# Paged windowed attention with rotary embedding, output projection and low-rank adapter layers

A Trainium2 kernel in raw Bass, and a series of changes to it. Each change is traced through the code, then its result is given.

The kernel first makes the keys and values of 16 tiles of 128 new tokens: the tensor engine multiplies into `gb[0]` and `gb[1]` in turn, the scalar, vector and Pool engines normalise and rotate, and the sync engine stores the rows to the DRAM buffer `newkv`. It then walks 16 tiles of two batches each; Pool gathers cached and new rows into `kv_s`, and the tensor, vector and scalar engines compute masked scores, exponentials and weighted values. The output projection, the residual and three adapter layers run one tile behind the attention, and the result leaves through the single buffer `xo`. Each engine has its own instruction stream, and explicit counting semaphores order them. The loops over tiles are hardware loops, so the thresholds of the waits are computed from the loop register, in the attention part by the class `Tile`.

## The inputs

The reference program's inputs, by name, type and shape:

~~~text
x: float32 [32, 64, 512]
itok_Bx257_0_4111: int32 [32, 257]
itok_B_37_3939: int32 [32]
itok_B_0_7: int32 [32]
itok_B_0_3: int32 [32]
itok_B_0_6: int32 [32]
L0_cond_Wq: float32 [512, 512]
L0_cond_Wk: float32 [256, 512]
L0_cond_Wv: float32 [256, 512]
L0_cond_Wo: float32 [512, 512]
L0_cond_q_norm_scale: float32 [64]
L0_cond_k_norm_scale: float32 [64]
L0_cond_k_blocks: float32 [4112, 4, 16, 64]
L0_cond_v_blocks: float32 [4112, 4, 16, 64]
L1_cond_weights: float32 [8, 64, 64]
L2_cond_W_base: float32 [512, 512]
L2_cond_Wt: float32 [512, 512]
L2_cond_A: float32 [4, 16, 512]
L2_cond_B_w: float32 [4, 512, 16]
L2_cond_Wp: float32 [512, 512]
L2_cond_scaling: float32 [4]
L3_cond_W: float32 [512, 512]
L3_cond_A: float32 [8, 16, 512]
L3_cond_Bm: float32 [8, 512, 16]
L3_cond_scalings: float32 [8]
~~~

## The kernel

This version passes the check below. Parts that the changes do not touch are left out, as marked.

~~~python
import concourse.bass as bass
from concourse import mybir
from contextlib import ExitStack
import numpy as np
NB, NT, D = 32, 64, 512
G, HD = 4, 64
BLOCK, WINDOW, NSLOT = 16, 256, 257
NPOOL = 16 * NSLOT
TILES = NB // 2
C = D // 128
WS = 21
NW = 5
WK = WS * BLOCK
CH = 3
KP = WK // CH
SP_ = KP // BLOCK
NE2, NE3, RANK = 4, 8, 16
NONE = 4096
NEG = 1.0e30
_WIDTHS = [("ident", 128), ("diff", WK), ("negc", WK), ("inv", 32), ("tpos", 1), ("e2", 1), ("e3", 1),
           ("slots", NSLOT), ("win", WS), ("order", NW * NW * NB), ("toff", NW * BLOCK), ("code", 1), ("off", 1),
           ("spread", SP_ * KP), ("ones", NB)]
# ... lines 23 to 26 left out
NCONST = _at
def constants():
    t = np.zeros((128, NCONST), np.float32)
    def put(name, a):
        c, w = CONST[name]
        t[:a.shape[0], c:c + w] = a.reshape(a.shape[0], w)
# ... lines 33 to 53 left out
class Tile:
    def __init__(self, j, c):
        self.j, self.c = j, c
    def n(self, per, plus):
        return self.j * (2 * per) + (per * self.c + plus)
    def part(self, u):
        return 2 * self.c + u
    def b(self, u, per, plus):
        return self.j * (4 * per) + (per * self.part(u) + plus)
    def ring(self, u):
        q, r = divmod(self.part(u), 4)
        return r, self.j * 48 + 48 * (q + 1)
def after(eng, sem, value):
    if not isinstance(value, int) or value > 0:
        eng.wait_ge(sem, value)
def build(nc, xt, xtok, kvrows, wkv, wq, wo, qs, ks, w1, wb, wt, a2t, b2t, wpt, s2, w3, a3t, b3t, s3,
          table, kvl, subj, ad2, ad3, const, out):
    f32, i32 = mybir.dt.float32, mybir.dt.int32
    ALU, ACT, AX = mybir.AluOpType, mybir.ActivationFunctionType, mybir.AxisListType.X
    ctx = ExitStack()
    with ctx:
        def sb(name, shape, dt=f32):
            return ctx.enter_context(nc.sbuf_tensor(name, shape, dt))
        def sem(name):
            return ctx.enter_context(nc.semaphore(name))
        newkv = nc.dram_tensor("newkv", [NB * NT, 2 * G * HD], f32).ap()
        newkv_t = newkv.rearrange("(n p) f -> n p f", p=128)
        cst = sb("cst", [128, NCONST])
        def con(name, rows=128):
            c, w = CONST[name]
            return cst[0:rows, c:c + w]
# ... lines 85 to 169 left out
        gb = [ctx.enter_context(nc.psum_tensor(f"gb{i}", [128, 512], f32)) for i in range(2)]
        sbk = [ctx.enter_context(nc.psum_tensor(f"sbk{i}", [128, 512], f32)) for i in range(2)]
        tb = [ctx.enter_context(nc.psum_tensor(f"tb{i}", [128, 512], f32)) for i in range(2)]
        ob = [ctx.enter_context(nc.psum_tensor(f"ob{i}", [128, 512], f32)) for i in range(2)]
        names = """l_const l_table l_kv l_scale l_wkv l_wq l_wo l_wb l_w3 l_up l_ad
            set_dve zeroed tab_ready sin_done
            blkd_ready blkrow_mm same_ready later_ready lose_mm wcode_ready win_mm rows_ready idx_mm idx_ready
            down_mm down_ev up_mm up_ev w_ident
            ka_mm ka_sq ka_ss ka_ms ka_rstd ka_n ka_t2 ka_rot ka_v
            q_mm q_sq q_ss q_ms q_rstd q_n q_t2 q_rot qt_mm qz_ready l_xq
            kt_mm kt_ev s_mm mask_band mask_start mask_ready negs_ready exp_done rinv_ready prob_ready
            pt_mm pt_ev pv_mm ot_ev idx_copied
            wo_mm x1_ready l_xtok l_subj l_w1 w1i_ready l1_mm x2_ready z2_mm z2_ready x3_mm x3_ready
            z3_mm z3_ready out_mm xo_ready stored""".split()
        S = {n: sem(n) for n in names}
        l_xt = [sem(f"l_xt{i}") for i in range(4)]
        kv_stored = [sem(f"kv_stored{i}") for i in range(2)]
        kv_old = [sem(f"kv_old{i}") for i in range(4)]
        kv_new = [sem(f"kv_new{i}") for i in range(4)]
        block = ctx.enter_context(nc.Block())
        def wait_alone(eng, *waits):
            waits = [(sem, v if isinstance(v, int) else eng.snap(eng.to_reg(v)))
                     for sem, v in waits if not isinstance(v, int) or v > 0]
            if waits:
                eng.wait_ge(S["l_const"], 16)
                for sem, v in waits:
                    eng.wait_ge(sem, v)
        HALF_A = TILES // 2
        @block.sync
        def _(sp):
            def load_xt(n, i):
                sp.dma_start(xt_s[i][:], xt[n]).then_inc(l_xt[i], 16)
            load_xt(0, 0)
            for c in range(C):
                sp.dma_start(wkv_s[:, c], wkv[:, c]).then_inc(S["l_wkv"], 16)
            for i in range(1, 4):
                load_xt(i, i)
            for w, src in (("q", qs), ("k", ks)):
                sp.dma_start(nscale[w][:], src.partition_broadcast(128)).then_inc(S["l_scale"], 16)
            sp.dma_start(wt_s, wt).then_inc(S["l_up"], 16)
            sp.dma_start(a2_s[:], a2t).then_inc(S["l_up"], 16)
            sp.dma_start(wpt_s, wpt).then_inc(S["l_up"], 16)
            sp.dma_start(b2_s[:], b2t).then_inc(S["l_up"], 16)
            def store_kv(n, i):
                sp.wait_ge(S["ka_rot"], n + 1)
                sp.wait_ge(S["ka_v"], n + 1)
                sp.dma_start(newkv_t[n], kvo[i][:]).then_inc(kv_stored[i], 16)
            sp.dma_start(wq_s[:], wq).then_inc(S["l_wq"], 16)
            sp.dma_start(wo_s[:], wo).then_inc(S["l_wo"], 16)
            sp.dma_start(wb_s[:], wb).then_inc(S["l_wb"], 16)
            sp.dma_start(w3_s[:], w3).then_inc(S["l_w3"], 16)
            sp.dma_start(a3_s[:], a3t).then_inc(S["l_w3"], 16)
            sp.dma_start(b3_s[:], b3t).then_inc(S["l_w3"], 16)
            with sp.Fori(0, TILES // 4 - 1) as j:
                for i in range(4):
                    sp.wait_ge(S["ka_mm"], j * 4 + (i + 1))
                    load_xt(j * 4 + (i + 4), i)
                    store_kv(j * 4 + i, i % 2)
            for n in range(TILES - 4, TILES):
                store_kv(n, n % 2)
            def load_xq(n, before):
                after(sp, S["q_mm"], before)
                sp.dma_start(xt_s[0][:], xt[n]).then_inc(S["l_xq"], 16)
            def tile(t, first, last):
                if not last:
                    load_xq(t.n(1, 1), t.n(1, 1))
                after(sp, S["x1_ready"], t.n(1, 0))
                sp.dma_start(xtok_s[:], xtok[t.n(1, 0)]).then_inc(S["l_xtok"], 16)
                sp.dma_start(subj_s[:], subj[t.n(1, 0)]).then_inc(S["l_subj"], 16)
                after(sp, S["w1i_ready"], t.n(1, 0))
                wait_alone(sp, (S["l_subj"], t.n(16, 16)))
                for u in range(2):
                    s = sp.value_load(subj_s[0:1, u:u + 1], min_val=0, max_val=7)
                    sp.dma_start(w1raw[64 * u:64 * u + 64, 64 * u:64 * u + 64], w1[s]).then_inc(S["l_w1"], 16)
                if not first:
                    sp.wait_ge(S["xo_ready"], t.n(1, 0))
                    sp.dma_start(out[t.n(1, -1)], xo[:]).then_inc(S["stored"], 16)
            sp.wait_ge(S["ka_mm"], TILES)
            load_xq(0, 0)
            sp.wait_ge(S["zeroed"], 1)
            tile(Tile(0, 0), True, False)
            with sp.Fori(0, TILES // 2 - 1) as j:
                for c in (1, 2):
                    tile(Tile(j, c), False, False)
            tile(Tile(TILES // 2 - 1, 1), False, True)
            sp.wait_ge(S["xo_ready"], TILES)
            sp.dma_start(out[TILES - 1], xo[:]).then_inc(S["stored"], 16)
            sp.wait_ge(S["stored"], 16 * (TILES + 1))
        @block.gpsimd
        def _(pool):
            nc.gpsimd.dma_start(tab_i[:], table).then_inc(S["l_table"], 16)
            nc.gpsimd.dma_start(kvc[:, 0:1], kvl.rearrange("(b a) -> b a", a=1)).then_inc(S["l_table"], 16)
            nc.gpsimd.memset(half[:], -0.5)
            nc.gpsimd.memset(qz[:], 0.0)
            nc.gpsimd.memset(up2[:], 0.0)
            nc.gpsimd.memset(z2m[:], 0.0)
            nc.gpsimd.memset(w1raw[:], 0.0).then_inc(S["zeroed"], 1)
            pool.wait_ge(S["zeroed"], 1)
            def rstd(w, h, ready, done, value):
                pool.wait_ge(S[ready], value)
                nc.gpsimd.tensor_tensor(nr[w]["rstd"][:], nr[w]["ms"][:], half[:, 0:h], ALU.pow).then_inc(S[done], 1)
            with pool.Fori(0, TILES) as i:
                rstd("k", 4, "ka_ms", "ka_rstd", i + 1)
            for name, w in (("l_wb", wb_s), ("l_w3", w3_s)):
# ... lines 274 to 278 left out
            def copy_index(t, u, k):
                i = (t.part(u) + k) % 2
                n = t.b(u, 1, k)
                src = idx_all[:, n:n + 1, :] if isinstance(n, int) else idx_all[:, bass.ds(n, 1), :]
                nc.gpsimd.tensor_copy(idx_b[i][:], src.rearrange("p a k -> p (a k)")).then_inc(S["idx_copied"], 1)
            def gather(t, u, k, new):
                r, done = t.ring(u + k)
                i = (t.part(u) + k) % 2
                for c in range(CH):
                    nc.gpsimd.indirect_dma_start(
                        kv_s[r][:, c, :], None, newkv if new else kvrows,
                        bass.IndirectOffsetOnAxis(ap=idx_b[i][:, new * CH + c:new * CH + c + 1], axis=0),
                        bounds_check=(NB * NT if new else NPOOL * BLOCK) - 1, oob_is_err=False,
                    ).then_inc((kv_new if new else kv_old)[r], 16)
            def lay_over(t, u, k):
                r, done = t.ring(u + k)
                wait_alone(pool, (kv_old[r], done))
                gather(t, u, k, 1)
            def norm(t, u, k):
                i = (t.part(u) + k) % 2
                for g in range(G):
                    wait_alone(pool, (S["rinv_ready"], t.b(u, 2, 2 * k + g // 2 + 1)))
                    nc.gpsimd.tensor_scalar(prob[i][:, g, :], prob[i][:, g, :], rinv[i][:, g:g + 1], 1.0,
                                            ALU.mult, ALU.mult).then_inc(S["prob_ready"], 1)
            def w1_ident(t):
                pool.wait_ge(S["l_w1"], t.n(32, 32))
                after(pool, S["l1_mm"], t.n(1, 0))
                nc.gpsimd.tensor_tensor(w1i[:], w1raw[:], ident, ALU.add).then_inc(S["w1i_ready"], 1)
# ... lines 307 to 328 left out
            for i in range(2):
                pool.wait_ge(kv_stored[i], 16 * TILES // 2)
            for k in range(2):
                lay_over(t0, 0, k)
# ... lines 333 to 339 left out
            slot(t0, 1, NB - 2)
            with pool.Fori(0, TILES // 2 - 2) as j:
                for c in (1, 2):
                    for u in range(2):
# ... lines 344 to 348 left out
        def _(act):
            act.dma_start(kvb[:], kvl.partition_broadcast(128)).then_inc(S["l_kv"], 16)
            act.dma_start(cst[:], const).then_inc(S["l_const"], 16)
            for d, s in ((scl2[0:64], s2), (scl3[:], s3), (idx2[:], ad2.partition_broadcast(128)),
                         (idx3[:], ad3.partition_broadcast(128))):
                act.dma_start(d, s).then_inc(S["l_ad"], 16)
            act.wait_ge(S["tab_ready"], 1)
            nc.scalar.activation(sinx[:], rest[:], ACT.Sin)
            nc.scalar.activation(cosx[:], turns[:], ACT.Sin).then_inc(S["sin_done"], 1)
            def key_tile(n, i, free):
                act.wait_ge(S["ka_mm"], n + 1)
                after(act, S["ka_ss"], n)
                nc.scalar.activation(nr["k"]["sq"][:], gb[i][:, 0:256].rearrange("p (g d) -> p g d", g=G),
                                     ACT.Square).then_inc(S["ka_sq"], 1)
                after(act, kv_stored[i], free)
                nc.scalar.activation(kvo[i][:, 256:512], gb[i][:, 256:512], ACT.Copy).then_inc(S["ka_v"], 1)
            for n in range(2):
                key_tile(n, n % 2, 0)
            with act.Fori(1, TILES // 2) as j:
                for i in range(2):
                    key_tile(j * 2 + i, i, j * 16)
            act.wait_ge(S["down_mm"], 1)
            nc.scalar.activation(down2[:], ob[0][:, 0:C * 64].rearrange("p (c r) -> p c r", c=C), ACT.Copy).then_inc(S["down_ev"], 1)
            act.wait_ge(S["zeroed"], 1)
            act.wait_ge(S["up_mm"], 1)
            nc.scalar.activation(up2[0:64, :], ob[1][0:64, :], ACT.Copy).then_inc(S["up_ev"], 1)
            def square(n):
                act.wait_ge(S["q_mm"], n)
                nc.scalar.activation(nr["q"]["sq"][:], gb[0][:].rearrange("p (h d) -> p h d", h=8),
                                     ACT.Square).then_inc(S["q_sq"], 1)
            def queries(n, used):
                act.wait_ge(S["qt_mm"], n)
                after(act, S["s_mm"], used)
                for h in range(2):
                    nc.scalar.activation(qz[64 * h:64 * h + 64, h], gb[1][64 * h:64 * h + 64, :],
                                         ACT.Copy).then_inc(S["qz_ready"], 1)
            def exps(t, u, k, g):
                i = (t.part(u) + k) % 2
                act.wait_ge(S["negs_ready"], t.b(u, 4, 4 * k + g + 1))
                after(act, S["pt_mm"], t.b(u, 4, 4 * (k - 2) + g + 1))
                nc.scalar.activation(prob[i][:, g, :], neg_s[:, g, :], ACT.Exp, bias=negmax[:, g:g + 1], scale=-1.0,
                                     accum_out=psum_p[i][:, g:g + 1]).then_inc(S["exp_done"], 1)
            def probs_t(t, u, g):
                act.wait_ge(S["pt_mm"], t.b(u, 4, g + 1))
                after(act, S["pv_mm"], t.b(u, 2, g // 2 - 1))
                nc.scalar.activation(pt_s[g][:], tb[g % 2][0:KP, 0:CH * 128].rearrange("p (c q) -> p c q", c=CH),
                                     ACT.Copy).then_inc(S["pt_ev"], 1)
            def attn_out(t, u):
                act.wait_ge(S["pv_mm"], t.b(u, 2, 2))
                after(act, S["wo_mm"], t.n(1, 0))
                nc.scalar.activation(ot_s[:, :, 64 * u:64 * u + 64],
                                     ob[u][:, 0:256].rearrange("p (k t) -> p k t", k=4), ACT.Copy).then_inc(S["ot_ev"], 1)
            def evac(src, dst, ready, value, done):
                act.wait_ge(S[ready], value)
                nc.scalar.activation(dst, src, ACT.Copy).then_inc(S[done], 1)
            def layer1(t):
                evac(gb[1][:].rearrange("p (c t) -> p c t", c=C), x2t[:], "l1_mm", t.n(1, 0), "x2_ready")
            def layer2(t):
                evac(gb[1][:].rearrange("p (c t) -> p c t", c=C), x3t[:], "x3_mm", t.n(1, 0), "x3_ready")
            def layer3(t):
                act.wait_ge(S["out_mm"], t.n(1, 0))
                act.wait_ge(S["stored"], t.n(16, 0))
                nc.scalar.activation(xo[:], gb[0][:], ACT.Copy).then_inc(S["xo_ready"], 1)
            def tile(t, first, last):
                exps(t, 0, 1, 0)
                exps(t, 0, 1, 1)
                probs_t(t, 0, 0)
                probs_t(t, 0, 1)
                exps(t, 0, 1, 2)
                if not first:
                    layer1(t)
                exps(t, 0, 1, 3)
                probs_t(t, 0, 2)
                probs_t(t, 0, 3)
                attn_out(t, 0)
                if not first:
                    layer2(t)
                if not last:
                    square(t.n(1, 2))
                if not first:
                    layer3(t)
                if not last:
                    queries(t.n(1, 2), t.b(1, 4, 4))
                for g in range(4):
                    probs_t(t, 1, g)
                if not last:
                    for g in range(3):
                        exps(t, 1, 1, g)
                attn_out(t, 1)
                if not last:
                    exps(t, 1, 1, 3)
            act.sem_inc(S["stored"], 16)
            square(1)
            queries(1, 0)
            for g in range(G):
                exps(Tile(0, 0), 0, 0, g)
            tile(Tile(0, 0), True, False)
            with act.Fori(0, TILES // 2 - 1) as j:
                for c in (1, 2):
                    tile(Tile(j, c), False, False)
            tile(Tile(TILES // 2 - 1, 1), False, True)
            end = Tile(TILES // 2, 0)
            layer1(end)
            layer2(end)
            layer3(end)
        @block.vector
        def _(dve):
            n_set = [0]
            def link(ins):
                n_set[0] += 1
                ins.then_inc(S["set_dve"], 1)
                dve.wait_ge(S["set_dve"], n_set[0])
            V = nc.vector
            dve.wait_ge(S["l_kv"], 16)
            V.tensor_scalar(kvi[:], kvb[:], 4, None, ALU.arith_shift_right)
            V.tensor_copy(pos[0:64, :], kvb[0:64].rearrange("p (n u) -> p n u", u=2)[:, :, 0])
            link(V.tensor_copy(pos[64:128, :], kvb[64:128].rearrange("p (n u) -> p n u", u=2)[:, :, 1]))
            link(V.tensor_copy(k0f[:], kvi[:]))
            V.tensor_copy(r0f[:], kvb[:])
            dve.wait_ge(S["l_const"], 16)
            link(V.tensor_scalar(pos[:], pos[:], con("tpos"), None, ALU.add))
            V.scalar_tensor_tensor(r0f[:], k0f[:], -16.0, r0f[:], ALU.mult, ALU.add)
            inv = con("inv").unsqueeze(1).to_broadcast([128, TILES, 32])
            link(V.tensor_tensor(ang[:], pos[:].unsqueeze(2).to_broadcast([128, TILES, 32]), inv, ALU.mult))
            MAGIC = 1.5 * 2.0 ** 23
            link(V.tensor_scalar(turns[:], ang[:], float(1.0 / (2.0 * np.pi)), MAGIC, ALU.mult, ALU.add))
            link(V.tensor_scalar(turns[:], turns[:], -MAGIC, None, ALU.add))
            c1 = 6.28125
            c2 = float(np.float32(np.round((2 * np.pi - c1) * 2.0 ** 22) / 2.0 ** 22))
            c3 = float(np.float32(2 * np.pi - c1 - c2))
            link(V.scalar_tensor_tensor(rest[:], turns[:], -c1, ang[:], ALU.mult, ALU.add))
            link(V.scalar_tensor_tensor(rest[:], turns[:], -c2, rest[:], ALU.mult, ALU.add))
            link(V.scalar_tensor_tensor(rest[:], turns[:], -c3, rest[:], ALU.mult, ALU.add))
            link(V.tensor_scalar(rest[:], rest[:], 3.1415925, -3.1415925, ALU.min, ALU.max))
            link(V.scalar_tensor_tensor(turns[:], rest[:], -1.0, rest[:], ALU.mult, ALU.max))
            V.tensor_scalar(turns[:], turns[:], -1.0, float(np.pi / 2), ALU.mult, ALU.add).then_inc(S["tab_ready"], 1)
            V.tensor_scalar(band[:], r0f[:], 2.0, WINDOW + 1.0, ALU.mult, ALU.add)
            V.tensor_scalar(start[:], k0f[:], -160000.0, 2555000.0, ALU.mult, ALU.add)
            link(V.tensor_scalar(limit[:], r0f[:], -1.0, -WINDOW - 0.5, ALU.mult, ALU.add))
            V.scalar_tensor_tensor(limit[:], r0f[:], 0.5, limit[:], ALU.add, ALU.mult)
            dve.wait_ge(S["l_ad"], 64)
            V.tensor_scalar(pick2[0:64], idx2[0:64], con("e2", 64), scl2[0:64], ALU.is_equal, ALU.mult)
            V.tensor_scalar(pick3[:], idx3[:], con("e3"), scl3[:], ALU.is_equal, ALU.mult)
            dve.wait_ge(S["l_scale"], 32)
            V.tensor_scalar(nscale["q"][:], nscale["q"][:], 1.0, None, ALU.add)
            link(V.tensor_scalar(nscale["k"][:], nscale["k"][:], 1.0, None, ALU.add))
            dve.wait_ge(S["sin_done"], 1)
            for w in ("k", "q"):
# ... lines 497 to 501 left out
                last = V.tensor_copy(nr[w]["ss"][:, 0:1], nscale[w][:, 0:1])
                link(last)
                link(V.tensor_scalar(sintab[w][:, :, 0:32], sintab[w][:, :, 0:32], -1.0, None, ALU.mult))
            def norm_rotate(w, h, src, dst, tab, names, value, gate=None, between=None):
                sq_d, ss_d, ms_d, rstd_d, n_d, t2_d, rot_d = names
                k = nr[w]
                dve.wait_ge(S[sq_d], value)
                V.reduce_sum(k["ss"][:], k["sq"][:], AX).then_inc(S[ss_d], 1)
                dve.wait_ge(S[ss_d], value)
                V.tensor_scalar(k["ms"][:], k["ss"][:], 1.0 / HD, 1e-6, ALU.mult, ALU.add).then_inc(S[ms_d], 1)
                if between:
                    between()
                if w == "k":
                    dve.wait_ge(S["ka_v"], value)
                dve.wait_ge(S[rstd_d], value)
                V.tensor_tensor(k["n"][:], src, k["rstd"][:].unsqueeze(2).to_broadcast([128, h, 64]),
                                ALU.mult).then_inc(S[n_d], 1)
                cos, sin = (x[w][:, tab:tab + 1, :] if isinstance(tab, int) else x[w][:, bass.ds(tab, 1), :] for x in (costab, sintab))
                dve.wait_ge(S[n_d], value)
                V.tensor_tensor(k["t1"][:], k["n"][:], cos.to_broadcast([128, h, 64]), ALU.mult)
                V.tensor_tensor(k["t2"][:, :, 0:32], k["n"][:, :, 32:64], sin[:, :, 0:32].to_broadcast([128, h, 32]), ALU.mult)
                V.tensor_tensor(k["t2"][:, :, 32:64], k["n"][:, :, 0:32], sin[:, :, 32:64].to_broadcast([128, h, 32]),
                                ALU.mult).then_inc(S[t2_d], 1)
                if gate:
                    gate()
                dve.wait_ge(S[t2_d], value)
                V.tensor_tensor(dst, k["t1"][:], k["t2"][:], ALU.add).then_inc(S[rot_d], 1)
            KN = ("ka_sq", "ka_ss", "ka_ms", "ka_rstd", "ka_n", "ka_t2", "ka_rot")
            QN = ("q_sq", "q_ss", "q_ms", "q_rstd", "q_n", "q_t2", "q_rot")
            def key_tile(n, i, free):
                norm_rotate("k", 4, gb[i][:, 0:256].rearrange("p (g d) -> p g d", g=G),
                            kvo[i][:, 0:256].rearrange("p (g d) -> p g d", g=G), n, KN, n + 1,
                            gate=lambda: after(dve, kv_stored[i], free))
            for n in range(2):
                key_tile(n, n, 0)
            with dve.Fori(1, HALF_A // 2) as j:
                for i in range(2):
                    key_tile(j * 2 + i, i, j * 16)
            dve.wait_ge(S["l_table"], 32)
            V.tensor_copy(tab_f[:], tab_i[:])
            link(V.tensor_scalar(kvc[:, 1:2], kvc[:, 0:1], 4, None, ALU.arith_shift_right))
            V.tensor_copy(kvcf[:, 1:2], kvc[:, 0:1])
            link(V.tensor_copy(kvcf[:, 0:1], kvc[:, 1:2]))
            V.scalar_tensor_tensor(kvcf[:, 1:2], kvcf[:, 0:1], -16.0, kvcf[:, 1:2], ALU.mult, ALU.add)
            link(V.tensor_scalar(want[:], con("win", NB), kvcf[:, 0:1], None, ALU.add))
            for s in range(WS):
                link(V.scalar_tensor_tensor(hit[:], con("slots", NB), want[:, s:s + 1], tab_f[:], ALU.is_equal, ALU.mult,
                                            accum_out=blk[:, s:s + 1]))
            V.tensor_tensor(blkd[:], blk[:].unsqueeze(2).to_broadcast([NB, WS, NB]),
                            con("ident", NB)[:, 0:NB].unsqueeze(1).to_broadcast([NB, WS, NB]), ALU.mult).then_inc(S["blkd_ready"], 1)
            link(V.tensor_scalar(wt_tok[:], con("toff", NB), kvcf[:, 1:2], None, ALU.subtract))
            V.tensor_scalar(code[:], wt_tok[:], con("code", NB), None, ALU.add)
            link(V.tensor_scalar(wt_ge[:], wt_tok[:], 0.0, None, ALU.is_ge))
            link(V.scalar_tensor_tensor(cover[:], wt_tok[:], float(NT), wt_ge[:], ALU.is_lt, ALU.mult))
            dve.wait_ge(S["blkrow_mm"], 1)
            HW = WS * NB // 2
            brow = blkrow[:].rearrange("p s b -> p (s b)")
            for i in range(2):
                last = V.tensor_copy(brow[:, HW * i:HW * i + HW], sbk[i][0:NB, 0:HW])
            link(last)
            for j in range(NW):
                last = V.tensor_scalar(same[:, j, :], brow, blk[:, WS - NW + j:WS - NW + j + 1], None, ALU.is_equal)
            last.then_inc(S["same_ready"], 1)
            dve.wait_ge(S["same_ready"], 1)
            V.tensor_tensor(later[:], same[:, :, (WS - NW) * NB:], con("order", NB).rearrange("p (j e) -> p j e", j=NW),
                            ALU.mult).then_inc(S["later_ready"], 1)
            link(V.tensor_scalar(rows[:, 0, :], brow[0:BLOCK], float(BLOCK), con("off", BLOCK), ALU.mult, ALU.add))
            dve.wait_ge(S["lose_mm"], 1)
            link(V.scalar_tensor_tensor(wins[:], tb[0][0:NB, 0:NW * BLOCK], 0.0, cover[:], ALU.is_equal, ALU.mult))
            V.tensor_tensor(wcode[:], wins[:], code[:], ALU.mult).then_inc(S["wcode_ready"], 1)
            dve.wait_ge(S["win_mm"], 1)
            for i in range(2):
                w = sbk[i][0:BLOCK, 0:HW]
                link(V.tensor_scalar(none[:, HW * i:HW * i + HW], w, 0.0, float(NONE), ALU.is_equal, ALU.mult))
                last = V.scalar_tensor_tensor(rows[:, 1, HW * i:HW * i + HW], w, -1.0, none[:, HW * i:HW * i + HW], ALU.add, ALU.add)
            last.then_inc(S["rows_ready"], 1)
            dve.wait_ge(S["idx_mm"], 1)
            V.tensor_copy(idx_all[:], tb[1][0:KP, 0:2 * CH * NB].rearrange("p (k b) -> p b k", b=NB)).then_inc(S["idx_ready"], 1)
            with dve.Fori(HALF_A // 2, TILES // 2) as j:
                for i in range(2):
                    key_tile(j * 2 + i, i, j * 16)
            dve.wait_ge(S["zeroed"], 1)
            def make_mask(t, u, k):
                m = mask[(t.part(u) + k) % 2]
                n = t.b(u, 1, k)
                col = (lambda a: a[:, n:n + 1]) if isinstance(n, int) else (lambda a: a[:, bass.ds(n, 1)])
                V.scalar_tensor_tensor(m[:], con("diff"), col(band), con("diff"), ALU.subtract, ALU.mult).then_inc(S["mask_band"], 1)
                dve.wait_ge(S["mask_band"], t.b(u, 1, k + 1))
                V.scalar_tensor_tensor(m[:], con("negc"), col(start), m[:], ALU.add, ALU.max).then_inc(S["mask_start"], 1)
                dve.wait_ge(S["mask_start"], t.b(u, 1, k + 1))
                V.tensor_scalar(m[:], m[:], col(limit), -NEG, ALU.is_gt, ALU.mult).then_inc(S["mask_ready"], 1)
            def keys_t(t, u, k):
                for p in range(2):
                    dve.wait_ge(S["kt_mm"], t.b(u, 2, 2 * k + p + 1))
                    after(dve, S["s_mm"], t.b(u, 4, 4 * k - 2 + 2 * p))
                    V.tensor_copy(kt_s[:, p, :], tb[p][:, 0:WK]).then_inc(S["kt_ev"], 1)
            def scores(t, u, k):
                dve.wait_ge(S["mask_ready"], t.b(u, 1, k + 1))
                for g in range(G):
                    wait_alone(dve, (S["s_mm"], t.b(u, 4, 4 * k + g + 1)),
                               (S["exp_done"], t.b(u, 4, 4 * (k - 1) + g + 1)))
                    V.tensor_tensor_reduce(out=neg_s[:, g, :], in0=sbk[g % 2][:, 0:WK], in1=mask[(t.part(u) + k) % 2][:],
                                           scale=-1.0 / 16, scalar=3.0e38, op0=ALU.add, op1=ALU.min,
                                           accum_out=negmax[:, g:g + 1]).then_inc(S["negs_ready"], 1)
            def inverse(t, u, k):
                i = (t.part(u) + k) % 2
                for p in range(2):
                    dve.wait_ge(S["exp_done"], t.b(u, 4, 4 * k + 2 * p + 2))
                    V.reciprocal(rinv[i][:, 2 * p:2 * p + 2], psum_p[i][:, 2 * p:2 * p + 2]).then_inc(S["rinv_ready"], 1)
            def query_tile(t, plus, between):
                norm_rotate("q", 8, gb[0][:].rearrange("p (h d) -> p h d", h=8), qrot[:].rearrange("p (h d) -> p h d", h=8),
                            t.n(1, plus), QN, t.n(1, plus + 1), between=between,
                            gate=lambda: after(dve, S["qt_mm"], t.n(1, plus)))
            def attn_residual(t):
                dve.wait_ge(S["wo_mm"], t.n(1, 0))
                dve.wait_ge(S["l_xtok"], t.n(16, 0))
                V.tensor_tensor(x1[:], gb[0][:], xtok_s[:], ALU.add).then_inc(S["x1_ready"], 1)
            def pick(t, z, ready, picks, rows_, bank, done):
                dve.wait_ge(S[ready], t.n(1, 0))
                n = t.n(2, -2)
                p = picks[0:rows_, n:n + 2] if isinstance(n, int) else picks[0:rows_, bass.ds(n, 2)]
                V.tensor_tensor(z[0:rows_, :].rearrange("p (u t) -> p u t", u=2),
                                gb[bank][0:rows_, 0:128].rearrange("p (u t) -> p u t", u=2),
                                p.unsqueeze(2).to_broadcast([rows_, 2, 64]), ALU.mult).then_inc(S[done], 1)
            def tile(t, first, last):
                keys_t(t, 0, 1)
                make_mask(t, 0, 1)
                if not first:
                    attn_residual(t)
                scores(t, 0, 1)
                inverse(t, 0, 1)
                if not first:
                    pick(t, z2m, "z2_mm", pick2, 64, 0, "z2_ready")
                if not last:
                    def between():
                        keys_t(t, 1, 1)
                        if not first:
                            pick(t, z3m, "z3_mm", pick3, 128, 1, "z3_ready")
                        make_mask(t, 1, 1)
                    query_tile(t, 1, between)
                    scores(t, 1, 1)
                    inverse(t, 1, 1)
                else:
                    pick(t, z3m, "z3_mm", pick3, 128, 1, "z3_ready")
            t0 = Tile(0, 0)
            def first_keys():
                make_mask(t0, 0, 0)
# ... lines 649 to 652 left out
            tile(t0, True, False)
            with dve.Fori(0, TILES // 2 - 1) as j:
                for c in (1, 2):
                    tile(Tile(j, c), False, False)
# ... lines 657 to 662 left out
        def _(pe):
            mm = nc.tensor.matmul
            def dense(bank, lhs, rhs, more=None):
                for c in range(C):
                    last = mm(bank, lhs(c), rhs(c), start=(c == 0), stop=(c == C - 1 and more is None))
                return last
            def key_tile(n, r, rounds, free):
                i = r % 2
                pe.wait_ge(l_xt[r], rounds)
                if not isinstance(free, int) or free > 0:
                    pe.wait_ge(S["ka_n"], free)
                    pe.wait_ge(S["ka_v"], free)
                dense(gb[i][:], lambda c: xt_s[r][:, c, :], lambda c: wkv_s[:, c, :]).then_inc(S["ka_mm"], 1)
            pe.wait_ge(S["l_wkv"], 16 * C)
            for n in range(4):
# ... lines 678 to 688 left out
            HW = WS * NB // 2
# ... lines 690 to 717 left out
            def queries(loads, bank_free):
                pe.wait_ge(S["l_xq"], loads)
                bank_free()
                dense(gb[0][:], lambda c: xt_s[0][:, c, :], lambda c: wq_s[:, c, :]).then_inc(S["q_mm"], 1)
            def queries_t(n):
                pe.wait_ge(S["q_rot"], n)
                o = gb[1][:].rearrange("p (a v q t) -> p a q v t", a=2, v=2, q=2)
                for k in range(4):
                    last = nc.tensor.transpose(o[:, k // 2, k % 2], qrot[:, 128 * k:128 * k + 128], ident)
                last.then_inc(S["qt_mm"], 1)
            def keys_t(t, u, k):
                r, done = t.ring(u + k)
                pe.wait_ge(kv_new[r], done)
                for p in range(2):
                    after(pe, S["pt_ev"], t.b(u, 4, 4 * (k - 2) + 3 + p))
                    for c in range(CH):
                        last = nc.tensor.transpose(tb[p][:, KP * c:KP * c + KP], kv_s[r][:, c, 128 * p:128 * p + 128],
                                                   ident[0:KP, 0:KP])
                    last.then_inc(S["kt_mm"], 1)
            def scores(t, u, k):
                if (t.part(u) + k) % 2 == 0:
                    pe.wait_ge(S["qz_ready"], t.n(2, 2 * ((u + k) // 2) + 2))
                for g in range(G):
                    p, h = g // 2, g % 2
                    pe.wait_ge(S["kt_ev"], t.b(u, 2, 2 * k + p + 1))
                    after(pe, S["negs_ready"], t.b(u, 4, 4 * k + g - 1))
                    v = (u + k) % 2
                    mm(sbk[g % 2][:, 0:WK], qz[:, h, 256 * p + 128 * v:256 * p + 128 * v + 128], kt_s[:, p, :],
                       start=True, stop=True).then_inc(S["s_mm"], 1)
            def probs_t(t, u, g, last_batch):
                i = t.part(u) % 2
                if g >= 2:
                    pe.wait_ge(S["pt_ev"], t.b(u, 4, g - 1))
                elif last_batch:
                    pe.wait_ge(S["pt_ev"], t.b(u, 4, g - 1))
                else:
                    pe.wait_ge(S["kt_ev"], t.b(u, 2, 2 + g + 1))
                pe.wait_ge(S["prob_ready"], t.b(u, 4, g + 1))
                for c in range(CH):
                    last = nc.tensor.transpose(tb[g % 2][0:KP, 128 * c:128 * c + 128], prob[i][:, g, KP * c:KP * c + KP], ident)
                last.then_inc(S["pt_mm"], 1)
            def values(t, u, p):
                r, _ = t.ring(u)
                pe.wait_ge(S["pt_ev"], t.b(u, 4, 2 * p + 2))
                after(pe, S["ot_ev"], t.b(u, 1, -1))
                for c in range(CH):
                    for h in range(2):
                        g = 2 * p + h
                        last = mm(ob[u][64 * h:64 * h + 64, 128 * p:128 * p + 128], kv_s[r][:, c, 256 + 64 * g:320 + 64 * g],
                                  pt_s[g][:, c, :], start=(c == 0), stop=(c == CH - 1))
                last.then_inc(S["pv_mm"], 1)
            def project(t):
                pe.wait_ge(S["ot_ev"], t.b(0, 1, 0))
                dense(gb[0][:], lambda c: ot_s[:, c, :], lambda c: wo_s[:, c, :]).then_inc(S["wo_mm"], 1)
            def layer1(t, queries_in_bank):
                pe.wait_ge(S["x1_ready"], t.n(1, 0))
                pe.wait_ge(S["w1i_ready"], t.n(1, 0))
                if queries_in_bank:
                    pe.wait_ge(S["qz_ready"], t.n(2, 2))
                for c in range(C):
                    last = mm(gb[1][:, 128 * c:128 * c + 128], x1[:, 128 * c:128 * c + 128], w1i[:], start=True, stop=True)
                last.then_inc(S["l1_mm"], 1)
            def ranks2(t):
                pe.wait_ge(S["x2_ready"], t.n(1, 0))
                dense(gb[0][0:64, 0:128], lambda c: down2[:, c, :], lambda c: x2t[:, c, :]).then_inc(S["z2_mm"], 1)
            def layer2(t):
                for k in range(C):
                    o = gb[1][:, 128 * k:128 * k + 128]
                    dense(o, lambda c: wb_s[:, c, 128 * k:128 * k + 128], lambda c: x2t[:, c, :], more=True)
                    if k == 0:
                        pe.wait_ge(S["z2_ready"], t.n(1, 0))
                    last = mm(o, up2[:, 128 * k:128 * k + 128], z2m[:], start=False, stop=True)
                last.then_inc(S["x3_mm"], 1)
            def ranks3(t):
                pe.wait_ge(S["x3_ready"], t.n(1, 0))
                dense(gb[1][:, 0:128], lambda c: a3_s[:, c, :], lambda c: x3t[:, c, :]).then_inc(S["z3_mm"], 1)
            def layer3(t, queries_in_bank):
                if queries_in_bank:
                    pe.wait_ge(S["q_n"], t.n(1, 2))
                dense(gb[0][:], lambda c: x3t[:, c, :], lambda c: w3_s[:, c, :], more=True)
                pe.wait_ge(S["z3_ready"], t.n(1, 0))
                mm(gb[0][:], z3m[:], b3_s[:], start=False, stop=True).then_inc(S["out_mm"], 1)
            def tile(t, first, last):
                keys_t(t, 0, 1)
                if not first:
                    project(t)
                scores(t, 0, 1)
                probs_t(t, 0, 0, False)
                probs_t(t, 0, 1, False)
                if not first:
                    layer1(t, True)
                values(t, 0, 0)
                probs_t(t, 0, 2, False)
                probs_t(t, 0, 3, False)
                if not first:
                    ranks2(t)
                values(t, 0, 1)
                if not first:
                    layer2(t)
                if not last:
                    queries(t.n(16, 32), (lambda: pe.wait_ge(S["q_n"], 1)) if first else (lambda: None))
                    keys_t(t, 1, 1)
                if not first:
                    ranks3(t)
                    layer3(t, not last)
                if not last:
                    queries_t(t.n(1, 2))
                probs_t(t, 1, 0, last)
                probs_t(t, 1, 1, last)
                values(t, 1, 0)
                probs_t(t, 1, 2, last)
                probs_t(t, 1, 3, last)
                if not last:
                    scores(t, 1, 1)
                values(t, 1, 1)
            pe.wait_ge(S["l_wq"], 16)
            def keys_out():
                pe.wait_ge(S["ka_n"], TILES)
                pe.wait_ge(S["ka_v"], TILES)
            queries(16, keys_out)
            pe.wait_ge(S["idx_ready"], 1)
# ... lines 839 to 857 left out
def kernel(x, itok_Bx257_0_4111, itok_B_37_3939, itok_B_0_7, itok_B_0_3, itok_B_0_6,
# ... lines 859 to 863 left out
    def chunks(a):
        a = np.asarray(a)
        return np.ascontiguousarray(a.reshape(-1, 128, a.shape[1]).transpose(1, 0, 2))
# ... lines 867 to 898 left out
    args = {n: nc.dram_tensor(n + "_dram", a.shape, mybir.dt.from_np(a.dtype), kind="ExternalInput").ap()
            for n, a in arrays.items()}
    out = nc.dram_tensor("out_dram", (TILES, 128, D), mybir.dt.float32, kind="ExternalOutput").ap()
# ... lines 902 to 905 left out
~~~

## The check

Each version is built for the chip and then run in the instruction-level simulator with its race detector on. The run must end, and the outputs must be finite and agree with the reference within bounds. A version can fail by a data race (a PSUM bank conflict among them), a semaphore race, a deadlock, NaN or inf, wrong values, a read of memory that it has not written, or a refusal by the build. The simulator fills memory that was never written with NaN and refuses most reads of bytes that still belong to an earlier tile.

## Change 1, to the kernel above

~~~diff
--- before.py
+++ after.py
@@ -254,7 +254,7 @@
             tile(Tile(TILES // 2 - 1, 1), False, True)
             sp.wait_ge(S["xo_ready"], TILES)
             sp.dma_start(out[TILES - 1], xo[:]).then_inc(S["stored"], 16)
-            sp.wait_ge(S["stored"], 16 * (TILES + 1))
+            sp.wait_ge(S["stored"], 16 * TILES)
         @block.gpsimd
         def _(pool):
             nc.gpsimd.dma_start(tab_i[:], table).then_inc(S["l_table"], 16)
@@ -407,7 +407,7 @@
                 evac(gb[1][:].rearrange("p (c t) -> p c t", c=C), x3t[:], "x3_mm", t.n(1, 0), "x3_ready")
             def layer3(t):
                 act.wait_ge(S["out_mm"], t.n(1, 0))
-                act.wait_ge(S["stored"], t.n(16, 0))
+                after(act, S["stored"], t.n(16, -16))
                 nc.scalar.activation(xo[:], gb[0][:], ACT.Copy).then_inc(S["xo_ready"], 1)
             def tile(t, first, last):
                 exps(t, 0, 1, 0)
@@ -437,7 +437,6 @@
                 attn_out(t, 1)
                 if not last:
                     exps(t, 1, 1, 3)
-            act.sem_inc(S["stored"], 16)
             square(1)
             queries(1, 0)
             for g in range(G):
@@ -768,6 +767,7 @@
                 last.then_inc(S["pv_mm"], 1)
             def project(t):
                 pe.wait_ge(S["ot_ev"], t.b(0, 1, 0))
+                after(pe, S["xo_ready"], t.n(1, -1))
                 dense(gb[0][:], lambda c: ot_s[:, c, :], lambda c: wo_s[:, c, :]).then_inc(S["wo_mm"], 1)
             def layer1(t, queries_in_bank):
                 pe.wait_ge(S["x1_ready"], t.n(1, 0))
~~~

The change removes the scalar engine's initial `sem_inc` on `stored`, lowers the waits on `stored` in `layer3` and at the end of the sync block by 16, and adds a wait on `xo_ready` to the tensor engine's `project`. Two things are to be checked: whether `layer3` overwrites `xo` only after its previous store has finished, and whether `project`'s wait on `xo_ready` can always be met.

`layer3` of tile n = `t.n(1, 0)` writes `xo` for the n-th time and raises `xo_ready` to n. The sync engine issues store n behind that count, and the store adds 16 to `stored`. Without the `sem_inc`, `stored` counts stores alone, and `t.n(16, -16)` is 16(n - 1), the sum of stores 1 to n - 1. Store n is issued only after that wait, so one store is in flight at a time and the count means that store n - 1 has landed. For n = 1 the threshold is 0. Fifteen stores come from the sync `tile` calls and one follows them, so `16 * TILES` = 256 is exactly all sixteen.

`project` of tile n waits for `ot_ev` at 2n, then for `xo_ready` at n - 1. The 2n-th `ot_ev` comes from `attn_out(t, 1)` of tile n - 1. In the scalar stream `layer3` of tile n - 1 stands ahead of it, and that queue is strict FIFO. Whenever the first wait is met, the `layer3` behind the second has already run, so the wait cannot block.

Verdict: it passes the check.

Result: the version passed the check.

## Change 2, to the kernel above

~~~diff
--- before.py
+++ after.py
@@ -580,7 +580,6 @@
             with dve.Fori(HALF_A // 2, TILES // 2) as j:
                 for i in range(2):
                     key_tile(j * 2 + i, i, j * 16)
-            dve.wait_ge(S["zeroed"], 1)
             def make_mask(t, u, k):
                 m = mask[(t.part(u) + k) % 2]
                 n = t.b(u, 1, k)
~~~

The change removes the vector engine's only explicit wait on `zeroed`, which stood after its last `key_tile` loop and before the attention and adapter work. Two things are to be checked: whether `pick` writes `z2m[0:64]` only after the Pool memset of `z2m` through some other chain of semaphores, and whether the tensor engine's read of all of `z2m` in `layer2` is ordered behind that memset.

The vector engine writes `z2m[0:64]` in `pick`, called from `tile`, after all 16 key tiles. Every key tile runs `dve.wait_ge(S[rstd_d], value)`, here `ka_rstd` from 1 to 16. Pool raises `ka_rstd` in `rstd`, and `pool.wait_ge(S["zeroed"], 1)` stands in the Pool stream ahead of the first `rstd`. `zeroed` is raised by the memset of `w1raw`, the fifth in a row; that of `z2m` is the fourth. The Trainium skill's "GPSIMD Engine Reference" says that a core starts the next instruction when its share of the last is finished, and that an instruction completes when all eight cores have. Completion of the fifth memset therefore covers the fourth, and the vector engine is behind both from its first key tile on.

`layer2` reads all of `z2m` in its matmul with `up2`. At `k == 0` the line `pe.wait_ge(S["z2_ready"], t.n(1, 0))` comes first, and `pick` raises that count. The chain memset, `zeroed`, `ka_rstd`, `pick`, `z2_ready` also covers the rows that `pick` leaves alone.

Verdict: it passes the check.

Result: the version passed the check.

## Change 3, to the kernel above

~~~diff
--- before.py
+++ after.py
@@ -369,7 +369,6 @@
                     key_tile(j * 2 + i, i, j * 16)
             act.wait_ge(S["down_mm"], 1)
             nc.scalar.activation(down2[:], ob[0][:, 0:C * 64].rearrange("p (c r) -> p c r", c=C), ACT.Copy).then_inc(S["down_ev"], 1)
-            act.wait_ge(S["zeroed"], 1)
             act.wait_ge(S["up_mm"], 1)
             nc.scalar.activation(up2[0:64, :], ob[1][0:64, :], ACT.Copy).then_inc(S["up_ev"], 1)
             def square(n):
~~~

The change removes the scalar engine's wait on `zeroed`, which stood before its copy from `ob[1]` into `up2[0:64, :]`. Two things are to be checked: whether the semaphores that the scalar engine waits on in its `key_tile` calls already place the Pool memset of `up2` before that copy, and whether the same chain places the memset of `qz` before the copies in `queries`.

In the scalar engine's `key_tile(n, i, free)` the line `after(act, S["ka_ss"], n)` waits for n row sums. Take n = 2. The second `V.reduce_sum` belongs to the vector engine's key tile 1, and in that stream it stands behind key tile 0's `dve.wait_ge(S[rstd_d], value)`, which asks for `ka_rstd` at 1. Pool raises `ka_rstd` in `rstd`, behind its own `pool.wait_ge(S["zeroed"], 1)`. `zeroed` hangs on the fifth of five memsets, and `up2` is the third. Each Pool core takes its instructions in order, and an instruction completes only when all eight cores are done, so `up2` is cleared before `ka_rstd` reaches 1. The copy into `up2[0:64, :]` follows key tile 15 in the scalar stream, well past that wait.

The memset of `qz` is the second of the five, so the same completion covers it. `queries(1, 0)` stands in the scalar stream after the copy into `up2`. Its writes to `qz[64 * h:64 * h + 64, h]` for both h therefore also follow key tile 2's wait, and with it `ka_rstd` and `zeroed`.

Verdict: it passes the check.

Result: the version passed the check.

## Change 4, on top of change 1

~~~diff
--- before.py
+++ after.py
@@ -369,7 +369,6 @@
                     key_tile(j * 2 + i, i, j * 16)
             act.wait_ge(S["down_mm"], 1)
             nc.scalar.activation(down2[:], ob[0][:, 0:C * 64].rearrange("p (c r) -> p c r", c=C), ACT.Copy).then_inc(S["down_ev"], 1)
-            act.wait_ge(S["zeroed"], 1)
             act.wait_ge(S["up_mm"], 1)
             nc.scalar.activation(up2[0:64, :], ob[1][0:64, :], ACT.Copy).then_inc(S["up_ev"], 1)
             def square(n):
@@ -614,6 +613,7 @@
             def attn_residual(t):
                 dve.wait_ge(S["wo_mm"], t.n(1, 0))
                 dve.wait_ge(S["l_xtok"], t.n(16, 0))
+                after(dve, S["l1_mm"], t.n(1, -1))
                 V.tensor_tensor(x1[:], gb[0][:], xtok_s[:], ALU.add).then_inc(S["x1_ready"], 1)
             def pick(t, z, ready, picks, rows_, bank, done):
                 dve.wait_ge(S[ready], t.n(1, 0))
~~~

The change removes the scalar engine's wait on `zeroed` before the copy into `up2`, and makes `attn_residual` wait on `l1_mm` before it writes `x1`. Two things are to be checked: whether the scalar engine's writes to `up2` and `qz` remain ordered after the Pool memsets, and whether the count `t.n(1, -1)` of `l1_mm` is always reached without the tensor engine waiting on that `attn_residual`.

The scalar engine's `key_tile(2, 0, 16)`, the first trip of its loop, waits for `kv_stored[0]` at 16. Store 0 gives that count, and the sync engine issues it behind `ka_rot` at 1. The vector engine raises `ka_rot` after waiting for `ka_rstd` at 1, and Pool raises that behind `pool.wait_ge(S["zeroed"], 1)`. `zeroed` belongs to the last of five memsets, `qz` and `up2` being the second and third; each Pool core works in order and completion needs all eight. The copy into `up2` and the later `queries` follow key tile 2 in the scalar stream, so both writes stay behind the memsets.

`attn_residual` of tile n = `t.n(1, 0)` asks for `l1_mm` at n - 1, which is 0 for n = 1. `layer1` adds one in each tile from 1 on, so the count comes from tile n - 1. That `layer1` waits for `x1_ready` at n - 1, from the preceding `attn_residual`, and not at n. It also precedes `project` of tile n in the tensor stream, whose `wo_mm` the vector engine has already waited for. The count is there.

Verdict: it passes the check.

Result: the version passed the check.

## Change 5, on top of change 1

~~~diff
--- before.py
+++ after.py
@@ -437,6 +437,7 @@
                 attn_out(t, 1)
                 if not last:
                     exps(t, 1, 1, 3)
+            act.sem_inc(S["stored"], 16)
             square(1)
             queries(1, 0)
             for g in range(G):
@@ -614,6 +615,7 @@
             def attn_residual(t):
                 dve.wait_ge(S["wo_mm"], t.n(1, 0))
                 dve.wait_ge(S["l_xtok"], t.n(16, 0))
+                after(dve, S["l1_mm"], t.n(1, -1))
                 V.tensor_tensor(x1[:], gb[0][:], xtok_s[:], ALU.add).then_inc(S["x1_ready"], 1)
             def pick(t, z, ready, picks, rows_, bank, done):
                 dve.wait_ge(S[ready], t.n(1, 0))
~~~

The change restores the scalar engine's `sem_inc` of 16 on `stored`, leaving the thresholds on `stored` as they are, and makes `attn_residual` wait on `l1_mm` before writing `x1`. Two things are to be checked: whether the thresholds on `stored` in `layer3` and at the sync block's end still prove that the stores from `xo` have finished, and whether the `l1_mm` count in `attn_residual` is always reachable.

`layer3` of tile n = `t.n(1, 0)` overwrites `xo` behind `after(act, S["stored"], t.n(16, -16))`, that is 16(n - 1). The restored `act.sem_inc(S["stored"], 16)` supplies 16 of that without any store, so the wait is met after n - 2 stores. Store n - 1, which reads `xo`, is left out of that count. Up to n = 14 another chain covers it: the tensor engine's `layer3` waits for `q_n` at n + 2, which needs the `load_xq` of sync `tile` n, issued on the same queue behind store n - 1. The Trainium skill's "DMA: Bandwidth & Descriptors" says that a semaphore increment lands only after every earlier write from its SDMA engine, and both transfers move 128 partitions, so they use all 16 engines. In `tile(Tile(TILES // 2 - 1, 1), False, True)`, n is 15 and `layer3(t, not last)` makes no such wait: the wait on `stored` covers the `sem_inc` and thirteen stores, while the fourteenth may still be reading `xo`. The scalar copy races with it.

The sync block's last wait, `16 * TILES`, is short by one store in the same way, but it stands after every `layer3`, so the race on `xo` is met first. The `l1_mm` count holds: `layer1` of tile n - 1 gives it, ahead of `project` of tile n in the tensor stream, and of `x1_ready` it needs the count n - 1.

Verdict: it fails with a data race.

Result: the version failed with a data race.

~~~text
RaceCondition: Single-core race (core 0)
WRITE(xo) without proper synchronization with prior op READ(xo) that updates stored to 240, but this WRITE only waited on stored >= 224. The prior op is SDMA packets on HWDGE queue of SP (qSPDynamicHW) engines 0,1,2,3,4,5,6,7,8,9,10,11,12,13,14,15 (#137 on engine 0).
Prior Instruction I-318 :  SP DMACopy wait:S[xo_ready]>=R[SP_tmp_203] out=[dt.float32@out_dram_set:R[SP_tmp_216][[512, 128], [1, 512]], R64[SP_bcreg1_lo:SP_bcreg1_hi]] in=[dt.float32@xo_set:[[512, 128], [1, 512]], R64[SP_bcreg1_lo:SP_bcreg1_hi]] queue=qSPDynamicHW mode=Copy oob_is_err=True cce_op=AluOpType.bypass single_packet=False ant_dge_precooked=True  update:S[stored]+=16
[cut]
~~~
